# Splitting normalisation from the transposes, and reordering the first-layer and channel-mixer task schedules

A Trainium2 kernel in raw Bass, reviewed for correctness before it was run.

## The reference

~~~python
import numpy as np
import jax
import jax.numpy as jnp
def _softmax(x, axis=-1):
    return jax.nn.softmax(x, axis=axis)
def _gelu(x):
    return jax.nn.gelu(x, approximate=True)
def _silu(x):
    return jax.nn.silu(x)
def _sigmoid(x):
    return jax.nn.sigmoid(x)
def _layernorm(x, axis=-1, eps=1e-05):
    m = jnp.mean(x, axis=axis, keepdims=True)
    v = jnp.var(x, axis=axis, keepdims=True)
    return (x - m) / jnp.sqrt(v + eps)
def _scatter_add(tgt, idx, src, axis=0):
    return tgt.at[idx].add(src)
def _segment_sum(src, seg, n):
    return jax.ops.segment_sum(src, seg, n)
kernel_name = 'mk_hybrid_d1_jaxref_r4_fb9d23'
def setup_inputs(seed: int=0):
    np.random.seed(seed)
    _w = jnp.asarray
    def _L0_attn_a_setup():
        import jax, jax.numpy as jnp
        import numpy as np
        import math
        BATCH, L, D_IN, N_STATE, D_OUT = (16, 512, 256, 256, 256)
        INIT_SCALE = 0.5
        CLAMP = 1000000.0
        LN_EPS = 1e-05
        key = jax.random.key(seed)
        ku, ka, kb, kc = jax.random.split(key, 4)
        u = jax.random.normal(ku, (BATCH, L, D_IN), dtype=jnp.float32)
        A_diag = jax.random.normal(ka, (N_STATE,), dtype=jnp.float32) * 0.1
        Bmat = jax.random.normal(kb, (N_STATE, D_IN), dtype=jnp.float32) * (INIT_SCALE / math.sqrt(D_IN))
        Cmat = jax.random.normal(kc, (D_OUT, N_STATE), dtype=jnp.float32) * (INIT_SCALE / math.sqrt(D_IN))
        Dmat = jnp.zeros((D_OUT, D_IN), dtype=jnp.float32)
        h0 = jnp.zeros((N_STATE,), dtype=jnp.float32)
        ln_gamma = jnp.ones((D_OUT,), dtype=jnp.float32)
        ln_beta = jnp.zeros((D_OUT,), dtype=jnp.float32)
        return {'u': u, 'A_diag': A_diag, 'Bmat': Bmat, 'Cmat': Cmat, 'Dmat': Dmat, 'h0': h0, 'ln_gamma': ln_gamma, 'ln_beta': ln_beta}
    _L0_attn_a_in = _L0_attn_a_setup()
    def _L0_attn_b_setup():
        import jax, jax.numpy as jnp
        import numpy as np
        B, T, C = (64, 64, 256)
        N_HEAD, HEAD_SIZE, KV_RANK = (16, 64, 128)
        BLOCK_SIZE = 64
        key = jax.random.key(seed)
        ks = jax.random.split(key, 5)
        HD = N_HEAD * HEAD_SIZE
        def init(k, shape):
            fan_in = shape[0]
            bound = 1.0 / np.sqrt(fan_in)
            return jax.random.uniform(k, shape, jnp.float32, -bound, bound)
        return {'x': jax.random.normal(ks[0], (B, T, C), jnp.float32), 'w_kv_down': init(ks[1], (C, KV_RANK)), 'w_kv_up': init(ks[2], (KV_RANK, 2 * HD)), 'w_q': init(ks[3], (C, HD)), 'w_out': init(ks[4], (HD, C))}
    _L0_attn_b_in = _L0_attn_b_setup()
    def _L0_ffn_setup():
        import jax, jax.numpy as jnp
        import numpy as np
        DIM = 256
        def _reference_tuple_inner(x, W_r, W_k, W_v, mu_r, mu_k):
            B, T, C = x.shape
            x_prev = jnp.concatenate([jnp.zeros((B, 1, C), x.dtype), x[:, :-1, :]], axis=1)
            xr = mu_r * x + (1.0 - mu_r) * x_prev
            xk = mu_k * x + (1.0 - mu_k) * x_prev
            r = jax.nn.sigmoid(jnp.einsum('btc,dc->btd', xr, W_r))
            k = jnp.einsum('btc,dc->btd', xk, W_k)
            k_act = jnp.square(jax.nn.relu(k))
            out = r * jnp.einsum('btc,dc->btd', k_act, W_v)
            new_state = x[:, -1, :]
            return (out, new_state)
        key = jax.random.key(seed)
        ks = jax.random.split(key, 6)
        B, T, C = (8, 512, DIM)
        x = jax.random.normal(ks[0], (B, T, C), dtype=jnp.float32)
        s = 1.0 / np.sqrt(C)
        W_r = jax.random.uniform(ks[1], (C, C), jnp.float32, -s, s)
        W_k = jax.random.uniform(ks[2], (C, C), jnp.float32, -s, s)
        W_v = jax.random.uniform(ks[3], (C, C), jnp.float32, -s, s)
        mu_r = jax.random.uniform(ks[4], (C,), jnp.float32)
        mu_k = jax.random.uniform(ks[5], (C,), jnp.float32)
        return {'x': x, 'W_r': W_r, 'W_k': W_k, 'W_v': W_v, 'mu_r': mu_r, 'mu_k': mu_k}
    _L0_ffn_in = _L0_ffn_setup()
    _d = {'L0_attn_a_u': _L0_attn_a_in['u'], 'L0_attn_a_A_diag': _L0_attn_a_in['A_diag'], 'L0_attn_a_Bmat': _L0_attn_a_in['Bmat'], 'L0_attn_a_Cmat': _L0_attn_a_in['Cmat'], 'L0_attn_a_Dmat': _L0_attn_a_in['Dmat'], 'L0_attn_a_h0': _L0_attn_a_in['h0'], 'L0_attn_a_ln_gamma': _L0_attn_a_in['ln_gamma'], 'L0_attn_a_ln_beta': _L0_attn_a_in['ln_beta'], 'L0_attn_b_w_kv_down': _L0_attn_b_in['w_kv_down'], 'L0_attn_b_w_kv_up': _L0_attn_b_in['w_kv_up'], 'L0_attn_b_w_q': _L0_attn_b_in['w_q'], 'L0_attn_b_w_out': _L0_attn_b_in['w_out'], 'L0_ffn_W_r': _L0_ffn_in['W_r'], 'L0_ffn_W_k': _L0_ffn_in['W_k'], 'L0_ffn_W_v': _L0_ffn_in['W_v'], 'L0_ffn_mu_r': _L0_ffn_in['mu_r'], 'L0_ffn_mu_k': _L0_ffn_in['mu_k']}
    _x0 = _d['L0_attn_a_u']
    _d['L0_attn_a_u'] = jax.random.normal(jax.random.fold_in(jax.random.key(seed), 1), (2, 2048, 256), dtype=_x0.dtype)
    del _x0
    return _d
def reference(L0_attn_a_u, L0_attn_a_A_diag, L0_attn_a_Bmat, L0_attn_a_Cmat, L0_attn_a_Dmat, L0_attn_a_h0, L0_attn_a_ln_gamma, L0_attn_a_ln_beta, L0_attn_b_w_kv_down, L0_attn_b_w_kv_up, L0_attn_b_w_q, L0_attn_b_w_out, L0_ffn_W_r, L0_ffn_W_k, L0_ffn_W_v, L0_ffn_mu_r, L0_ffn_mu_k):
    def _L0_attn_a_ref(u, A_diag, Bmat, Cmat, Dmat, h0, ln_gamma, ln_beta):
        import jax, jax.numpy as jnp
        import numpy as np
        import math
        BATCH, L, D_IN, N_STATE, D_OUT = (16, 512, 256, 256, 256)
        INIT_SCALE = 0.5
        CLAMP = 1000000.0
        LN_EPS = 1e-05
        a = -jax.nn.softplus(A_diag)
        bu = jnp.einsum('bld,nd->lbn', u, Bmat)
        def step(x, bu_t):
            x = a * x + bu_t
            return (x, x)
        x_init = jnp.broadcast_to(h0, (u.shape[0], h0.shape[0]))
        _, xs = jax.lax.scan(step, x_init, bu)
        y = jnp.einsum('lbn,on->blo', xs, Cmat) + jnp.einsum('bld,od->blo', u, Dmat)
        act = jax.nn.gelu(y, approximate=False)
        mean = jnp.mean(act, axis=-1, keepdims=True)
        var = jnp.var(act, axis=-1, keepdims=True)
        normed = (act - mean) * jax.lax.rsqrt(var + LN_EPS) * ln_gamma + ln_beta
        return jnp.nan_to_num(normed, nan=0.0, posinf=CLAMP, neginf=-CLAMP)
    def _L0_attn_b_ref(x, w_kv_down, w_kv_up, w_q, w_out):
        import jax, jax.numpy as jnp
        import numpy as np
        B, T, C = (64, 64, 256)
        N_HEAD, HEAD_SIZE, KV_RANK = (16, 64, 128)
        BLOCK_SIZE = 64
        Bx, Tx, Cx = x.shape
        HD = N_HEAD * HEAD_SIZE
        latent_kv = x @ w_kv_down
        kv = latent_kv @ w_kv_up
        k, v = (kv[..., :HD], kv[..., HD:])
        k = k.reshape(Bx, Tx, N_HEAD, HEAD_SIZE)
        v = v.reshape(Bx, Tx, N_HEAD, HEAD_SIZE)
        q = (x @ w_q).reshape(Bx, Tx, N_HEAD, HEAD_SIZE)
        scale = HEAD_SIZE ** (-0.5)
        att = jnp.einsum('bqhd,bkhd->bhqk', q, k) * scale
        causal = jnp.tril(jnp.ones((Tx, Tx), dtype=bool))
        att = jnp.where(causal, att, -jnp.inf)
        att = jax.nn.softmax(att, axis=-1)
        y = jnp.einsum('bhqk,bkhd->bqhd', att, v)
        y = y.reshape(Bx, Tx, HD)
        return y @ w_out
    def _L0_ffn_ref(x, W_r, W_k, W_v, mu_r, mu_k):
        import jax, jax.numpy as jnp
        import numpy as np
        DIM = 256
        def _reference_tuple_inner(x, W_r, W_k, W_v, mu_r, mu_k):
            B, T, C = x.shape
            x_prev = jnp.concatenate([jnp.zeros((B, 1, C), x.dtype), x[:, :-1, :]], axis=1)
            xr = mu_r * x + (1.0 - mu_r) * x_prev
            xk = mu_k * x + (1.0 - mu_k) * x_prev
            r = jax.nn.sigmoid(jnp.einsum('btc,dc->btd', xr, W_r))
            k = jnp.einsum('btc,dc->btd', xk, W_k)
            k_act = jnp.square(jax.nn.relu(k))
            out = r * jnp.einsum('btc,dc->btd', k_act, W_v)
            new_state = x[:, -1, :]
            return (out, new_state)
        return _reference_tuple_inner(x, W_r, W_k, W_v, mu_r, mu_k)[0]
    x = L0_attn_a_u
    x = x + _L0_attn_a_ref(_layernorm(x, axis=-1), L0_attn_a_A_diag, L0_attn_a_Bmat, L0_attn_a_Cmat, L0_attn_a_Dmat, L0_attn_a_h0, L0_attn_a_ln_gamma, L0_attn_a_ln_beta)
    x = x + _L0_ffn_ref(_layernorm(x, axis=-1), L0_ffn_W_r, L0_ffn_W_k, L0_ffn_W_v, L0_ffn_mu_r, L0_ffn_mu_k)
    x = x + _L0_attn_b_ref(_layernorm(x, axis=-1), L0_attn_b_w_kv_down, L0_attn_b_w_kv_up, L0_attn_b_w_q, L0_attn_b_w_out)
    x = x + _L0_ffn_ref(_layernorm(x, axis=-1), L0_ffn_W_r, L0_ffn_W_k, L0_ffn_W_v, L0_ffn_mu_r, L0_ffn_mu_k)
    return x
_drawn_inputs = setup_inputs
def setup_inputs(seed=0):
    import zlib
    import numpy as np
    out = dict(_drawn_inputs(seed))
    spreads = {'L0_attn_a_Dmat': (0.0, 0.1),
     'L0_attn_a_h0': (0.0, 0.8),
     'L0_attn_a_ln_gamma': (1.0, 0.2),
     'L0_attn_a_ln_beta': (0.0, 0.1)}
    factors = {'L0_attn_b_w_kv_down': 3.969,
     'L0_attn_b_w_kv_up': 4.249,
     'L0_attn_b_w_q': 8.0,
     'L0_attn_b_w_out': 4.303,
     'L0_ffn_mu_r': 4.636}
    for name, (base, spread) in spreads.items():
        noise = np.random.default_rng([zlib.crc32(name.encode()), seed]).standard_normal(out[name].shape)
        drawn = base * np.exp(spread * noise) if base else spread * noise
        out[name] = jnp.asarray(drawn.astype(out[name].dtype))
    for name, factor in factors.items():
        out[name] = (out[name] * factor).astype(out[name].dtype)
    return out
~~~

## The kernel before

This version passed the check below.

Parts that the change does not touch are left out, as marked.

~~~python
from contextlib import ExitStack
import concourse.bass as bass
from concourse import mybir
ALU = mybir.AluOpType
ACT = mybir.ActivationFunctionType
AX = mybir.AxisListType
F32 = mybir.dt.float32
F32R = mybir.dt.float32r
BF16 = mybir.dt.bfloat16
P = 128
NB, T, C = 2, 2048, 256
CH = C // P
BLK = 512
NBLK = T // BLK
TPB = BLK // P
NT = T // P
NBL = NB * NBLK
NH, DH = 16, 64
NPAIR = NH // 2
RANK = 128
EPS = 1e-5
CLAMP = 1e6
MASKED = -3.0e38
WPC = 2 * P + P + P + C
NPROB = 4
NQ = 4
NKS, NVS = 7, 6
LEAD = 20
MIX = [(1, 0), (1, 1), (0, 0), (0, 1)]
UNITS = [(b, p, j) for b in range(NB) for p in range(NPAIR) for j in range(NBLK)]
NU = len(UNITS)
STATS_BEFORE = {(0, 1, 0): 1, (1, 2, 0): 0}
# ... lines 33 to 41 left out
class Plan:
    def __init__(self):
        self.tasks, self.bank = [], {}
        self.normal, self.stats, self.roots, self.acc = {}, {}, {}, {}
        self.n_normal = self.n_stats = self.n_roots = self.n_acc = self.step = self.turn = 0
        self.count = [0] * 8
        self.in_steps, self.done = False, set()
        self.kinds, self.nth = {}, {}
        self.start, self.step_of = [], {}
        for idx in range(NU):
            self.start.append(len(self.step_of))
            for t in range(TPB * (UNITS[idx][2] + 1)):
                self.step_of[idx, t] = len(self.step_of)
        self.freed = [None] * 8
        self.phases()
    def take(self, task, *groups):
        entries = []
        for g in groups:
            free = [self.freed[b] for b in g if self.freed[b]]
            self.count[g[0]] += 1
            mark = (g[0], self.count[g[0]])
            for b in g:
                self.freed[b] = mark
            entries.append((g, free, mark))
        self.bank[task] = entries
    def any_bank(self, n):
        out = [((self.turn + i) % 8,) for i in range(n)]
        self.turn += n
        return out
    def one_bank(self):
        if self.in_steps:
            return (7,)
        self.turn += 1
        return ((7, 0, 1, 2, 3)[self.turn % 5],)
    def add(self, *task):
        kind = task[0]
        self.tasks.append(task)
        self.normal[task] = self.n_normal
        self.kinds[kind] = self.kinds.get(kind, 0) + 1
        self.nth[task] = self.kinds[kind]
        if kind in ("ssm_front", "turn"):
            self.n_normal += TPB
            self.take(task, *self.any_bank(CH))
        elif kind in ("tail_norm", "att_normal"):
            self.n_normal += 2
        elif kind in ("ssm_states", "ssm_output", "update"):
            self.take(task, *self.any_bank(2))
        elif kind == "products":
            self.take(task, *self.any_bank(4))
        elif kind in ("x_stats", "g_stats"):
            self.stats[task] = self.n_stats
            self.n_stats += 1
        elif kind == "inverse_std":
            self.n_roots += 1
            self.roots[task] = self.n_roots
        elif kind in ("query", "key", "value", "turn_max", "latent", "denominators", "turn_tiles", "project"):
            self.take(task, self.one_bank())
        elif kind == "maximum":
            self.take(task, (5, 6))
        elif kind == "score":
            n = 2 * (self.step_of[task[1:]] % 2)
            self.take(task, (n,), (n + 1,))
        elif kind == "accumulate":
            _, idx, t = task
            x0 = P * max(0, t - TPB * UNITS[idx][2])
            if t:
                self.n_acc += 2 if t == 1 and x0 else 1
            self.acc[idx, t] = self.n_acc
    def seq_stats(self, b, parts):
        out = []
        for i in range(parts):
            piece = [("x_stats", "seq", b, k) for k in range(b * NT + i * NT // parts, b * NT + (i + 1) * NT // parts)]
            if i == parts - 1:
                piece.append(("inverse_std", "seq", b, b * NT, (b + 1) * NT))
            out.append(piece)
        return out
    def add_all(self, tasks):
        for task in tasks:
            self.add(*task)
    def phases(self):
        self.first_layers()
        self.attention()
        self.freed = [None] * 8
        self.channel("b", self.mixer_stats(1, 3, NBLK - 1))
    def mixer_stats(self, b, version, parts):
        return [[(*t, version) for t in piece] for piece in self.seq_stats(b, parts)]
    def first_layers(self):
        def stats(*blocks):
            for k in range(blocks[0] * TPB, (blocks[-1] + 1) * TPB):
                self.add("x_stats", "ssm", 0, k, 0)
            self.add("inverse_std", "ssm", blocks[0], blocks[0] * TPB, (blocks[-1] + 1) * TPB, 0)
        stats(0)
        self.add("ssm_front", 0)
        self.add("ssm_setup")
        stats(*range(1, NBLK))
        self.add("ssm_front", 1)
        self.add("mixer_weights", "a")
        for k in range(NBL + 4):
            tail, mixed, updated = k - 1, k - 2, k - 3
            if k < NBL:
                self.add("ssm_states", k)
            if 0 <= updated < NBL:
                self.add("square", "a", updated)
                self.add("update", "a", updated)
            if 0 <= mixed < NBL:
                self.add("turn", "a", mixed)
                self.add("mix_tokens", "a", mixed)
            if 0 <= tail < NBL:
                self.add("tail_norm", tail * TPB)
            if k < NBL:
                self.add("ssm_output", k)
            if k == 0:
                stats(*range(NBLK, NBL))
            if k + 2 < NBL:
                self.add("ssm_front", k + 2)
            if 0 <= tail < NBL:
                self.add("tail_add", tail * TPB)
                self.add("tail_norm", tail * TPB + 2)
                self.add("tail_add", tail * TPB + 2)
            if 0 <= mixed < NBL:
                self.add("products", "a", mixed)
            for n in range(tail * TPB, (tail + 1) * TPB):
                if 0 <= tail < NBL:
                    self.add("x_stats", "seq", tail // NBLK, n, 1)
            for n in range(k * TPB, (k + 1) * TPB):
                if k < NBL:
                    self.add("g_stats", n)
            if k <= NBL:
                self.add("inverse_std", "round", k, max(0, tail) * TPB, min(k + 1, NBL) * TPB, 0)
            if 0 <= k - 4 < NBLK:
                for n in range((k - 4) * TPB, (k - 3) * TPB):
                    self.add("x_stats", "seq", 0, n, 2)
            if k - 4 == NBLK - 1:
                self.add("inverse_std", "seq", 0, 0, NT, 2)
    def channel(self, w, between):
        between = between + [[]] * (NBL + 1 - len(between))
        self.add("channel_start", w)
        self.add("turn", w, 0)
        self.add("mixer_weights", w)
        self.add("mix_tokens", w, 0)
        self.add("turn", w, 1)
        for i in range(NBL + 1):
            if i < NBL:
                self.add("products", w, i)
            for piece in between[i]:
                self.add_all(piece if isinstance(piece, list) else [piece])
            if i + 1 < NBL:
                self.add("mix_tokens", w, i + 1)
            if i + 2 < NBL:
                self.add("turn", w, i + 2)
            if i < NBL:
                self.add("square", w, i)
            if i:
                self.add("update", w, i - 1)
    def need(self, *task):
        if task in self.done:
            return
        self.done.add(task)
        kind = task[0]
        if kind == "turn_tiles":
            _, b, t = task
            if b:
                self.need("query", self.unit_of(b - 1, NPAIR - 1, t // TPB))
            self.need("att_normal", b, t)
        elif kind == "latent":
            _, b, j = task
            if b:
                self.need("key", self.unit_of(b - 1, NPAIR - 1, j))
                self.need("value", self.unit_of(b - 1, NPAIR - 1, j))
            for t in range(j * TPB, (j + 1) * TPB, 2):
                self.need("turn_tiles", b, t)
        elif kind in ("query", "key", "value"):
            b, p, j = UNITS[task[1]]
            self.need("latent", b, j)
            self.need("load_pair", b * NPAIR + p)
            if kind == "query" and task[1] >= NQ:
                assert ("score", task[1] - NQ, TPB * (UNITS[task[1] - NQ][2] + 1) - 1) in self.done
        elif kind == "maximum":
            _, idx, c, t = task
            self.need("query", idx)
            self.need("key", idx - UNITS[idx][2] + c)
        elif kind == "load_pair" and task[1] >= 2:
            assert ("project", (task[1] - 1) * NBLK - 1, 1) in self.done
        elif kind == "minus_max" and task[1]:
            self.need("turn_max", task[1] - 1)
# ... lines 227 to 242 left out
    def unit_of(b, p, j):
        return (b * NPAIR + p) * NBLK + j
    def fillers(self):
        out, start = [], self.start
        for idx, (b, p, j) in enumerate(UNITS):
# ... lines 248 to 257 left out
            out.append((max(start[first] + 4 if j >= 2 else start[first] - LEAD - 8, at + TPB * j - 14 - early), at + TPB * j - 3 - early, ("value", idx)))
        return sorted(out, key=lambda x: x[:2])
    def attention(self):
        self.freed = [None] * 8
# ... lines 262 to 282 left out
        def filler(latest):
            open_ = sorted((x for x in fillers if x[0] <= s and x[2] not in self.done), key=lambda x: x[1])
            if open_ and open_[0][1] <= latest:
                fillers.remove(open_[0])
# ... lines 287 to 313 left out
        for s in range(0, len(steps) + 2, 2):
            for b in [STATS_BEFORE[UNITS[i]] for i in range(NU) if s == self.start[i] and UNITS[i] in STATS_BEFORE]:
                side += self.mixer_stats(b, 2 if b else 3, NBLK)
            urgent = max([self.start[i] + TPB * (UNITS[i][2] + 1) for i in range(NU) if self.start[i] <= s + 4])
            goal = min(len(maxima), max(urgent, min(s + 2 + LEAD, at + 3)))
# ... lines 319 to 350 left out
def build(nc, u, wA, wF, wKD, wPair, aDiag, h0, gb, mu, out):
    plan = Plan()
    tasks, step_of = plan.tasks, plan.step_of
    with ExitStack() as ctx:
        def sb(where, name, shape, dt=F32):
            return where.enter_context(nc.sbuf_tensor(name, shape, dt))
        def sem(name):
            return ctx.enter_context(nc.semaphore(name))
        scores = ctx.enter_context(nc.psum_tensor("scores", [P, 4, BLK], F32))
        heads_out = ctx.enter_context(nc.psum_tensor("heads_out", [P, BLK], F32))
        two_heads = ctx.enter_context(nc.psum_tensor("two_heads", [P, 2, BLK], F32))
        beside = ctx.enter_context(nc.psum_tensor("beside", [P, BLK], F32))
# ... lines 363 to 365 left out
        def bank(task, i=0):
            return banks[plan.bank[task][i][0][0]]
        def free(task, i=0):
            return [(emptied[b], n) for b, n in plan.bank[task][i][1]]
        def full(task, i=0):
            b, n = plan.bank[task][i][2]
            return filled[b], n
        def empty(task, i=0):
            b, n = plan.bank[task][i][2]
            return emptied[b], n
        x_in = [sem(f"x_in{i}") for i in range(NBL)]
        small_in, wA_in, mu_in, wF_in, kd_in, wP_in, stored = (
            sem(s) for s in ("small_in", "wA_in", "mu_in", "wF_in", "kd_in", "wP_in", "stored"))
        ident_zero, ident_ok, att_fill, att_const, mask_rows = (
            sem(s) for s in ("ident_zero", "ident_ok", "att_fill", "att_const", "mask_rows"))
        bn_stats, bn_aggr, normalised, var_eps, root, rstd_ok = (
            sem(s) for s in ("bn_stats", "bn_aggr", "normalised", "var_eps", "root", "rstd_ok"))
        minus_mean_ok, zeros_ok, soft_v, soft_a, decay_ok = (
            sem(s) for s in ("minus_mean_ok", "zeros_ok", "soft_v", "soft_a", "decay_ok"))
# ... lines 385 to 393 left out
        X = sb(ctx, "X", [P, NB * NT, C])
        ident = sb(ctx, "ident", [P, P])
        ident16 = sb(ctx, "ident16", [P, P], BF16)
        mean_var = sb(ctx, "mean_var", [P, NB * NT, 2])
        stats = sb(ctx, "stats", [P, 4, 6])
        std = sb(ctx, "std", [P, NB * NT])
        rstd = sb(ctx, "rstd", [P, NB * NT])
# ... lines 401 to 404 left out
        def channel_memory(where, w):
            return {"xn": sb(where, f"xnF{w}", [P, 2, TPB, C]), "xT": sb(where, f"xTF{w}", [P, 2, CH, BLK + 1]),
                    "mix": sb(where, f"mix{w}", [P, 2, 2, CH, BLK]), "relu": sb(where, f"relu{w}", [P, CH, BLK]),
                    "kact": sb(where, f"kact{w}", [P, 2, CH, BLK]),
                    "gate": sb(where, f"gate{w}", [P, 2, TPB, C]), "upd": sb(where, f"upd{w}", [P, 2, TPB, C])}
        M = {}
        with ExitStack() as tail_scope:
            gamma_beta = sb(tail_scope, "gamma_beta", [P, 2, C])
            G = sb(tail_scope, "G", [P, NB * NT, C])
# ... lines 414 to 425 left out
            state0 = sb(tail_scope, "state0", [P, CH])
            xn = sb(tail_scope, "xn", [P, 2, TPB, C])
            xT = sb(tail_scope, "xT", [P, 3, CH, BLK])
            xs = sb(tail_scope, "xs", [P, 2, CH, BLK])
            M["a"] = channel_memory(tail_scope, "a")
        with ExitStack() as ph:
# ... lines 432 to 445 left out
            V = [sb(ph, f"V{i}", [P, TPB, P]) for i in range(NVS)]
# ... lines 447 to 456 left out
            maskK_rows = sb(ph, "maskK_rows", [P, 2, P], F32R)
            part_max = sb(ph, "part_max", [P, TPB, 2, NBLK])
            row_max = sb(ph, "row_max", [P, TPB, 2, DH])
            rden = sb(ph, "rden", [P, BLK])
            oT = [sb(ph, f"oT{i}", [P, BLK]) for i in range(2)]
            oT_hi = sb(ph, "oT_hi", [P, BLK], F32R)
            oT_lo = sb(ph, "oT_lo", [P, BLK], F32R)
        with ExitStack() as ph:
            M["b"] = channel_memory(ph, "b")
            wgt["b"] = channel_weights(ph, "b")
        def wp(n, a, z):
            return wP_hi[n % 2][:, a:z], wP_lo[n % 2][:, a:z]
        def unit(idx):
            b, p, j = UNITS[idx]
            return b, b * NPAIR + p, j
        def head(h):
            return slice(h * DH, (h + 1) * DH)
        def last_step(idx):
            return idx, TPB * (UNITS[idx][2] + 1) - 1
        def last_of_pair(idx):
            return last_step(idx // NBLK * NBLK + NBLK - 1)
        def seq_roots(b, version):
            return plan.roots["inverse_std", "seq", b, b * NT, (b + 1) * NT, version]
        def ssm_roots(i):
            a, z = (0, 1) if i == 0 else (1, NBLK) if i < NBLK else (NBLK, NBL)
            return plan.roots["inverse_std", "ssm", a, a * TPB, z * TPB, 0]
        def round_roots(k):
            return plan.roots["inverse_std", "round", k, max(0, k - 1) * TPB, min(k + 1, NBL) * TPB, 0]
        def turn_roots(f, i):
            return round_roots(i + 1) if f == "a" else seq_roots(i // NBLK, 3)
        att_end = ("project", NU - 1, 1)
        def tensor_program(pe):
            w = Waits(pe)
            def product(dst, pairs, first=True, last=True):
                for n, (l, r) in enumerate(pairs):
                    made = pe.matmul(dst, l, r, start=first and n == 0, stop=last and n == len(pairs) - 1)
                return made
            def transposed(task, xn_of):
                for h in range(CH):
                    for s, v in free(task, h):
                        w.wait_ge(s, v)
                    for t in range(TPB):
                        w.wait_ge(normalised, plan.normal[task] + t + 1)
                        w.wait_ge(ident_ok, 2)
                        made = pe.transpose(bank(task, h)[:, t * P:(t + 1) * P], xn_of(t)[:, h * P:(h + 1) * P], ident[:, :])
                    made.then_inc(full(task, h)[0], 1)
            for task in tasks:
                kind = task[0]
                if kind == "ssm_front":
                    i = task[1]
                    transposed(task, lambda t: xn[:, i % 2, t, :])
                elif kind == "ssm_states":
                    i = task[1]
                    w.wait_ge(*empty(("ssm_front", i), 1))
                    w.wait_ge(wA_in, 16)
                    for m in range(CH):
                        for s, v in free(task, m):
                            w.wait_ge(s, v)
                        pairs = [(wA_sb[:, 0, c, m * P:(m + 1) * P], xT[:, i % 3, c, :]) for c in range(CH)]
                        product(bank(task, m), pairs).then_inc(full(task, m)[0], 1)
                elif kind == "ssm_output":
                    i = task[1]
                    s_, x = i % 2, i % 3
                    for m in range(CH):
                        w.wait_ge(*empty(("ssm_states", i), m))
                    for t in range(0, TPB, 2):
                        for s, v in free(task, t // 2):
                            w.wait_ge(s, v)
                        for q in range(2):
                            cols = slice((t + q) * P, (t + q + 1) * P)
                            pairs = [(xT[:, x, c, cols], wA_sb[:, 2, c, :]) for c in range(CH)]
                            pairs += [(xs[:, s_, c, cols], wA_sb[:, 1, c, :]) for c in range(CH)]
                            made = product(bank(task, t // 2)[:, q * C:(q + 1) * C], pairs)
                        made.then_inc(full(task, t // 2)[0], 1)
                elif kind == "channel_start":
                    w.wait_ge(*empty(att_end))
                elif kind == "turn":
                    _, f, i = task
                    transposed(task, lambda t: M[f]["xn"][:, i % 2, t, :])
                elif kind == "products":
                    _, f, i = task
                    wt, mix = wgt[f]["w"], M[f]["mix"][:, i % 2]
                    w.wait_ge(wF_in, 16 if f == "a" else 32)
                    w.wait_ge(ffn[f]["mix"], 4 * i + 2)
                    for m in range(CH):
                        for s, v in free(task, m):
                            w.wait_ge(s, v)
                        pairs = [(wt[:, 1, c, m * P:(m + 1) * P], mix[:, 1, c, :]) for c in range(CH)]
                        product(bank(task, m), pairs).then_inc(full(task, m)[0], 1)
                    w.wait_ge(ffn[f]["mix"], 4 * i + 4)
                    for t0 in range(0, TPB, 2):
                        k = CH + t0 // 2
                        for s, v in free(task, k):
                            w.wait_ge(s, v)
                        for q in range(2):
                            cols = slice((t0 + q) * P, (t0 + q + 1) * P)
                            pairs = [(mix[:, 0, c, cols], wt[:, 0, c, :]) for c in range(CH)]
                            made = product(bank(task, k)[:, q * C:(q + 1) * C], pairs)
                        made.then_inc(full(task, k)[0], 1)
                elif kind == "update":
                    _, f, i = task
                    wt, kact = wgt[f]["w"], M[f]["kact"][:, i % 2]
                    w.wait_ge(ffn[f]["kact"], 2 * i + 2)
                    for t0 in range(0, TPB, 2):
                        for s, v in free(task, t0 // 2):
                            w.wait_ge(s, v)
                        for q in range(2):
                            cols = slice((t0 + q) * P, (t0 + q + 1) * P)
                            pairs = [(kact[:, c, cols], wt[:, 2, c, :]) for c in range(CH)]
                            made = product(bank(task, t0 // 2)[:, q * C:(q + 1) * C], pairs)
# ... lines 567 to 569 left out
                elif kind == "turn_tiles":
                    _, b, t = task
                    for s, v in free(task):
                        w.wait_ge(s, v)
                    w.wait_ge(normalised, plan.normal["att_normal", b, t] + 2)
                    for h in range(CH):
                        for q in range(2):
# ... lines 577 to 683 left out
                elif kind == "denominators":
                    idx = task[1]
                    for s, v in free(task):
                        w.wait_ge(s, v)
                    w.wait_ge(acc_ok, plan.acc[last_step(idx)])
                    for h in range(2):
                        made = pe.matmul(bank(task)[head(h), :], ones[:, :], acc[idx % 2][:, h, :], start=True, stop=True)
# ... lines 691 to 701 left out
        def vector_program(ve):
# ... lines 703 to 707 left out
            def normalise(dst, src, k):
                ve.tensor_scalar(dst, src, mean_var[:, k, 0:1], rstd[:, k:k + 1], ALU.subtract, ALU.mult).then_inc(normalised, 1)
            def tile_stats(task, k, src):
                n = plan.stats[task]
                w.wait_ge(bn_aggr, n - 3)
                w.wait_ge(minus_mean_ok, n_roots)
                if task[-1] == 3:
                    w.wait_ge(normalised, plan.normal[task])
                ve.bn_stats(stats[:, n % 4, :], src).then_inc(bn_stats, 1)
                w.wait_ge(bn_stats, n + 1)
                ve.bn_aggr(mean_var[:, k, :], stats[:, n % 4, :]).then_inc(bn_aggr, 1)
            n_stats = n_roots = 0
            for task in tasks:
                kind = task[0]
                if kind == "x_stats":
# ... lines 723 to 729 left out
                    else:
                        w.wait_ge(*empty(("project", plan.unit_of(b, NPAIR - 1, k % NT // TPB), 1)))
                    tile_stats(task, k, X[:, k, :])
                    n_stats += 1
# ... lines 734 to 738 left out
                elif kind == "inverse_std":
                    a, z, n = task[3], task[4], plan.roots[task]
                    w.wait_ge(bn_aggr, n_stats)
                    ve.tensor_scalar(std[:, a:z], mean_var[:, a:z, 1], EPS, None, ALU.add).then_inc(var_eps, 1)
                    w.wait_ge(root, n)
                    ve.reciprocal(rstd[:, a:z], std[:, a:z]).then_inc(rstd_ok, 1)
                    w.wait_ge(rstd_ok, n)
                    w.wait_ge(normalised, plan.normal[task])
                    ve.scalar_tensor_tensor(out=minus_mean[:, a:z], in0=mean_var[:, a:z, 0], scalar=-1.0, in1=rstd[:, a:z],
                                            op0=ALU.mult, op1=ALU.mult).then_inc(minus_mean_ok, 1)
# ... lines 749 to 762 left out
                elif kind == "ssm_states":
                    i = task[1]
                    s_, j = i % 2, i % NBLK
                    for m in range(CH):
                        w.wait_ge(*full(task, m))
# ... lines 768 to 792 left out
                elif kind == "channel_start":
                    w.wait_ge(*empty(att_end))
                elif kind == "turn":
                    _, f, i = task
                    b, j = divmod(i, NBLK)
                    s_, xT, done = i % 2, M[f]["xT"], ffn[f]
                    w.wait_ge(done["mix"], 4 * (i - 1))
# ... lines 800 to 802 left out
                    else:
                        w.wait_ge(*empty(("turn", f, i - 1), 1))
                        ve.tensor_copy(xT[:, s_, :, 0:1], xT[:, 1 - s_, :, BLK:BLK + 1]).then_inc(done["edge"], 1)
                elif kind == "mix_tokens":
                    _, f, i = task
                    s_, xT, mix, done = i % 2, M[f]["xT"], M[f]["mix"], ffn[f]
# ... lines 809 to 831 left out
                elif kind == "load_pair":
# ... lines 833 to 835 left out
                    if n >= 2:
                        w.wait_ge(*full(("project", (n - 1) * NBLK - 1, 1)))
                    split(wP_hi[s_][:, :], wP_lo[s_][:, :], wP_raw[:, :], wP_hi_ok, wP_ok, n + 1)
                elif kind == "att_normal":
# ... lines 840 to 852 left out
                elif kind == "latent":
                    _, b, j = task
                    cols = slice(j * BLK, (j + 1) * BLK)
                    w.wait_ge(lat_hi_ok, b * NBLK + j + 1)
                    ve.tensor_tensor(lat_lo[:, cols], bank(task), lat_hi[:, cols], ALU.subtract).then_inc(empty(task)[0], 1)
                elif kind == "query":
                    idx = task[1]
                    w.wait_ge(q_hi_ok, plan.nth[task])
                    ve.scalar_tensor_tensor(out=q_lo[idx % NQ][:, :], in0=bank(task), scalar=DH ** -0.5, in1=q_hi[idx % NQ][:, :],
                                            op0=ALU.mult, op1=ALU.subtract).then_inc(empty(task)[0], 1)
                elif kind == "key":
                    idx = task[1]
                    w.wait_ge(k_hi_ok, plan.nth[task])
                    ve.tensor_tensor(k_lo[idx % NKS][:, :], bank(task), k_hi[idx % NKS][:, :], ALU.subtract).then_inc(empty(task)[0], 1)
                elif kind == "maximum":
# ... lines 868 to 873 left out
                    idx = task[1]
                    j = UNITS[idx][2]
                    w.wait_ge(*empty(("maximum", idx, j, TPB - 1)))
                    if idx:
                        w.wait_ge(*full(("turn_max", idx - 1)))
                    else:
                        w.wait_ge(att_fill, 6)
                    ve.reduce_max(row_max[:, :, :, 0:1], part_max[:, :, :, 0:j + 1], AX.X).then_inc(row_max_ok, 1)
                elif kind == "invert":
                    _, idx, i = task
                    cols = slice(i * P, (i + 1) * P)
                    w.wait_ge(*empty(("denominators", idx)))
                    ve.reciprocal(rden[:, cols], rden[:, cols]).then_inc(inverted, 1)
                elif kind == "project":
                    _, idx, half = task
                    b, p, j = UNITS[idx]
                    k = b * NT + j * TPB + 2 * half
                    w.wait_ge(*full(task))
                    if p:
                        w.wait_ge(*empty(("project", idx - NBLK, half)))
                    ve.tensor_tensor(X[:, k:k + 2, :], X[:, k:k + 2, :], bank(task).rearrange("p (t c) -> p t c", c=C), ALU.add).then_inc(empty(task)[0], 1)
        def scalar_program(ac):
            w = Waits(ac)
            def normalise(dst, src, k):
                return ac.activation(dst, src, ACT.Identity, bias=minus_mean[:, k:k + 1], scale=rstd[:, k:k + 1])
            for task in tasks:
                kind = task[0]
                if kind == "inverse_std":
                    a, z, n = task[3], task[4], plan.roots[task]
                    w.wait_ge(var_eps, n)
                    ac.activation(std[:, a:z], std[:, a:z], ACT.Sqrt).then_inc(root, 1)
                elif kind == "ssm_front":
                    i = task[1]
                    w.wait_ge(minus_mean_ok, ssm_roots(i))
                    if i >= 2:
                        w.wait_ge(*full(("ssm_front", i - 2), 1))
                    for t in range(TPB):
                        normalise(xn[:, i % 2, t, :], X[:, i * TPB + t, :], i * TPB + t).then_inc(normalised, 1)
                    for h in range(CH):
                        w.wait_ge(*full(task, h))
                        if i >= 3:
                            w.wait_ge(*full(("ssm_output", i - 3), 1))
                        ac.activation(xT[:, i % 3, h, :], bank(task, h), ACT.Copy).then_inc(empty(task, h)[0], 1)
                elif kind == "ssm_setup":
                    w.wait_ge(soft_v, 2)
                    ac.activation(a_log[:, :], a_abs[:, :], ACT.Exp).then_inc(soft_a, 1)
                    w.wait_ge(soft_a, 1)
                    ac.activation(a_log[:, :], a_log[:, :], ACT.Ln, bias=1.0).then_inc(soft_a, 1)
                elif kind == "ssm_output":
                    i = task[1]
                    for t in range(0, TPB, 2):
                        k = i * TPB + t
                        w.wait_ge(*full(task, t // 2))
                        ac.activation(G[:, k:k + 2, :], bank(task, t // 2).rearrange("p (t c) -> p t c", c=C), ACT.Gelu).then_inc(empty(task, t // 2)[0], 1)
                elif kind == "tail_norm":
                    k = task[1]
                    m = k // 2
                    w.wait_ge(minus_mean_ok, round_roots(k // TPB))
                    w.wait_ge(nan_to_num, m - 1)
                    for q in range(2):
                        normalise(nrm[:, m % 2, q, :], G[:, k + q, :], k + q).then_inc(normalised, 1)
                elif kind == "channel_start":
                    w.wait_ge(*empty(att_end))
                elif kind == "turn":
                    _, f, i = task
                    w.wait_ge(minus_mean_ok, turn_roots(f, i))
                    if i >= 2:
                        w.wait_ge(*full(("turn", f, i - 2), 1))
                    for t in range(TPB):
                        normalise(M[f]["xn"][:, i % 2, t, :], X[:, i * TPB + t, :], i * TPB + t).then_inc(normalised, 1)
                    for h in range(CH):
                        w.wait_ge(*full(task, h))
                        w.wait_ge(ffn[f]["mix"], 4 * (i - 1))
                        w.wait_ge(ffn[f]["mix_old"], 4 * (i - 1))
                        ac.activation(M[f]["xT"][:, i % 2, h, 1:BLK + 1], bank(task, h), ACT.Copy).then_inc(empty(task, h)[0], 1)
                elif kind == "mix_tokens":
                    _, f, i = task
                    w.wait_ge(mu_ok, 1 if f == "a" else 2)
                    if i >= 2:
                        w.wait_ge(*full(("products", f, i - 2), 3))
                    for n, (r, h) in enumerate(MIX):
                        w.wait_ge(*empty(("turn", f, i), h))
                        w.wait_ge(ffn[f]["edge"], i + 1)
                        ac.activation(M[f]["mix"][:, i % 2, r, h, :], M[f]["xT"][:, i % 2, h, 0:BLK], ACT.Copy,
                                      scale=wgt[f]["one_mu"][:, r, h:h + 1]).then_inc(ffn[f]["mix_old"], 1)
                elif kind == "products":
                    _, f, i = task
                    for m in range(CH):
                        w.wait_ge(*full(task, m))
                        w.wait_ge(ffn[f]["kact"], 2 * (i - 1) + m + 1)
                        ac.activation(M[f]["relu"][:, m, :], bank(task, m), ACT.Relu).then_inc(empty(task, m)[0], 1)
                    for t0 in range(0, TPB, 2):
                        k = CH + t0 // 2
                        w.wait_ge(*full(task, k))
                        w.wait_ge(ffn[f]["x_plus_ffn"], 2 * (i - 1))
                        ac.activation(M[f]["gate"][:, i % 2, t0:t0 + 2, :], bank(task, k).rearrange("p (t c) -> p t c", c=C),
                                      ACT.Sigmoid).then_inc(empty(task, k)[0], 1)
                elif kind == "square":
                    _, f, i = task
                    if i >= 2:
                        w.wait_ge(*full(("update", f, i - 2), 1))
                    for m in range(CH):
# ... lines 976 to 979 left out
                elif kind == "turn_tiles":
# ... lines 981 to 983 left out
                    if b:
                        w.wait_ge(*full(("query", plan.unit_of(b - 1, NPAIR - 1, t // TPB))))
                    ac.activation(axT_hi[:, :, cols], bank(task).rearrange("p (h x) -> p h x", h=CH), ACT.Copy).then_inc(att_xT_hi_ok, 1)
                elif kind == "latent":
                    _, b, j = task
                    w.wait_ge(*full(task))
                    if b:
                        w.wait_ge(*full(("key", plan.unit_of(b - 1, NPAIR - 1, j))))
                        w.wait_ge(*full(("value", plan.unit_of(b - 1, NPAIR - 1, j))))
                    ac.activation(lat_hi[:, j * BLK:(j + 1) * BLK], bank(task), ACT.Copy).then_inc(lat_hi_ok, 1)
                elif kind == "query":
# ... lines 995 to 1017 left out
                elif kind == "score":
# ... lines 1019 to 1021 left out
                    if step >= NPROB:
                        old, was = list(step_of)[step - NPROB]
                        w.wait_ge(weighed, step - NPROB + 1)
                        w.wait_ge(acc_ok, plan.acc[old, max(was, 1)])
                    for h in range(2):
                        w.wait_ge(*full(task, h))
# ... lines 1028 to 1045 left out
        def gpsimd_program(po):
# ... lines 1047 to 1053 left out
            for task in tasks:
                kind = task[0]
                if kind == "tail_norm":
                    k = task[1]
                    m = k // 2
                    two = nrm[:, m % 2, :, :]
                    w.wait_ge(normalised, plan.normal[task] + 2)
                    w.wait_ge(small_in, 48)
                    po.tensor_tensor(two, two, gamma_beta[:, 0:1, :].broadcast_to([P, 2, C]), ALU.mult).then_inc(act_gamma, 1)
# ... lines 1063 to 1093 left out
                elif kind == "accumulate":
# ... lines 1095 to 1109 left out
                    else:
                        w.wait_ge(acc_ok, plan.acc[idx, t - 1])
                        po.tensor_tensor(total[:, :, x0:], total[:, :, x0:], new[:, :, x0:], ALU.add).then_inc(acc_ok, 1)
                elif kind == "scale_out":
# ... lines 1114 to 1161 left out
def kernel(L0_attn_a_u, L0_attn_a_A_diag, L0_attn_a_Bmat, L0_attn_a_Cmat, L0_attn_a_Dmat, L0_attn_a_h0,
# ... lines 1163 to 1172 left out
    HD = NH * DH
# ... lines 1174 to 1188 left out
    args = [nc.dram_tensor(k, v.shape, mybir.dt.from_np(v.dtype), kind="ExternalInput").ap() for k, v in arrays.items()]
    out = nc.dram_tensor("out", (NB * T, C), F32, kind="ExternalOutput").ap()
# ... lines 1191 to 1194 left out
~~~

## The change

The ScalarE normalisation of a block becomes its own task (`ssm_normal`, `turn_normal`), separate from the transposes and the PSUM copies (`ssm_front`, `turn`). It can then be placed earlier, so that TensorE finds its transpose inputs ready. In the first layers, `square` moves next to its `products`, and both `tail_norm` tasks run before the `tail_add` tasks. In the channel mixer, normalisation runs three blocks ahead and `mix_tokens` is issued before `products`, so ScalarE and VectorE work under the matmuls.

~~~diff
--- before.py
+++ after.py
@@ -78,10 +78,11 @@
         self.tasks.append(task)
         self.normal[task] = self.n_normal
         self.kinds[kind] = self.kinds.get(kind, 0) + 1
         self.nth[task] = self.kinds[kind]
-        if kind in ("ssm_front", "turn"):
+        if kind in ("ssm_normal", "turn_normal"):
             self.n_normal += TPB
+        elif kind in ("ssm_front", "turn"):
             self.take(task, *self.any_bank(CH))
         elif kind in ("tail_norm", "att_normal"):
             self.n_normal += 2
         elif kind in ("ssm_states", "ssm_output", "update"):
@@ -130,37 +131,43 @@
             for k in range(blocks[0] * TPB, (blocks[-1] + 1) * TPB):
                 self.add("x_stats", "ssm", 0, k, 0)
             self.add("inverse_std", "ssm", blocks[0], blocks[0] * TPB, (blocks[-1] + 1) * TPB, 0)
         stats(0)
+        self.add("ssm_normal", 0)
         self.add("ssm_front", 0)
         self.add("ssm_setup")
         stats(*range(1, NBLK))
+        self.add("ssm_normal", 1)
         self.add("ssm_front", 1)
         self.add("mixer_weights", "a")
         for k in range(NBL + 4):
             tail, mixed, updated = k - 1, k - 2, k - 3
             if k < NBL:
                 self.add("ssm_states", k)
+            if 0 <= mixed < NBL:
+                self.add("turn_normal", "a", mixed)
             if 0 <= updated < NBL:
-                self.add("square", "a", updated)
                 self.add("update", "a", updated)
             if 0 <= mixed < NBL:
                 self.add("turn", "a", mixed)
                 self.add("mix_tokens", "a", mixed)
             if 0 <= tail < NBL:
                 self.add("tail_norm", tail * TPB)
+                self.add("tail_norm", tail * TPB + 2)
+            if k == 0:
+                stats(*range(NBLK, NBL))
+            if k + 2 < NBL:
+                self.add("ssm_normal", k + 2)
             if k < NBL:
                 self.add("ssm_output", k)
-            if k == 0:
-                stats(*range(NBLK, NBL))
             if k + 2 < NBL:
                 self.add("ssm_front", k + 2)
             if 0 <= tail < NBL:
                 self.add("tail_add", tail * TPB)
-                self.add("tail_norm", tail * TPB + 2)
                 self.add("tail_add", tail * TPB + 2)
             if 0 <= mixed < NBL:
                 self.add("products", "a", mixed)
+                self.add("square", "a", mixed)
             for n in range(tail * TPB, (tail + 1) * TPB):
                 if 0 <= tail < NBL:
                     self.add("x_stats", "seq", tail // NBLK, n, 1)
             for n in range(k * TPB, (k + 1) * TPB):
@@ -175,23 +182,27 @@
                 self.add("inverse_std", "seq", 0, 0, NT, 2)
     def channel(self, w, between):
         between = between + [[]] * (NBL + 1 - len(between))
         self.add("channel_start", w)
-        self.add("turn", w, 0)
         self.add("mixer_weights", w)
-        self.add("mix_tokens", w, 0)
-        self.add("turn", w, 1)
+        for i in range(2):
+            self.add("turn_normal", w, i)
+            self.add("turn", w, i)
+        self.add("turn_normal", w, 2)
         for i in range(NBL + 1):
+            if i == 0:
+                self.add("mix_tokens", w, 0)
+            if i + 1 < NBL:
+                self.add("mix_tokens", w, i + 1)
             if i < NBL:
                 self.add("products", w, i)
+                self.add("square", w, i)
             for piece in between[i]:
                 self.add_all(piece if isinstance(piece, list) else [piece])
-            if i + 1 < NBL:
-                self.add("mix_tokens", w, i + 1)
             if i + 2 < NBL:
                 self.add("turn", w, i + 2)
-            if i < NBL:
-                self.add("square", w, i)
+            if i + 3 < NBL:
+                self.add("turn_normal", w, i + 3)
             if i:
                 self.add("update", w, i - 1)
     def need(self, *task):
         if task in self.done:
@@ -490,22 +501,22 @@
             def product(dst, pairs, first=True, last=True):
                 for n, (l, r) in enumerate(pairs):
                     made = pe.matmul(dst, l, r, start=first and n == 0, stop=last and n == len(pairs) - 1)
                 return made
-            def transposed(task, xn_of):
+            def transposed(task, normal, xn_of):
                 for h in range(CH):
                     for s, v in free(task, h):
                         w.wait_ge(s, v)
                     for t in range(TPB):
-                        w.wait_ge(normalised, plan.normal[task] + t + 1)
+                        w.wait_ge(normalised, plan.normal[normal] + t + 1)
                         w.wait_ge(ident_ok, 2)
                         made = pe.transpose(bank(task, h)[:, t * P:(t + 1) * P], xn_of(t)[:, h * P:(h + 1) * P], ident[:, :])
                     made.then_inc(full(task, h)[0], 1)
             for task in tasks:
                 kind = task[0]
                 if kind == "ssm_front":
                     i = task[1]
-                    transposed(task, lambda t: xn[:, i % 2, t, :])
+                    transposed(task, ("ssm_normal", i), lambda t: xn[:, i % 2, t, :])
                 elif kind == "ssm_states":
                     i = task[1]
                     w.wait_ge(*empty(("ssm_front", i), 1))
                     w.wait_ge(wA_in, 16)
@@ -531,9 +542,9 @@
                 elif kind == "channel_start":
                     w.wait_ge(*empty(att_end))
                 elif kind == "turn":
                     _, f, i = task
-                    transposed(task, lambda t: M[f]["xn"][:, i % 2, t, :])
+                    transposed(task, ("turn_normal", f, i), lambda t: M[f]["xn"][:, i % 2, t, :])
                 elif kind == "products":
                     _, f, i = task
                     wt, mix = wgt[f]["w"], M[f]["mix"][:, i % 2]
                     w.wait_ge(wF_in, 16 if f == "a" else 32)
@@ -901,15 +912,17 @@
                 if kind == "inverse_std":
                     a, z, n = task[3], task[4], plan.roots[task]
                     w.wait_ge(var_eps, n)
                     ac.activation(std[:, a:z], std[:, a:z], ACT.Sqrt).then_inc(root, 1)
-                elif kind == "ssm_front":
+                elif kind == "ssm_normal":
                     i = task[1]
                     w.wait_ge(minus_mean_ok, ssm_roots(i))
                     if i >= 2:
                         w.wait_ge(*full(("ssm_front", i - 2), 1))
                     for t in range(TPB):
                         normalise(xn[:, i % 2, t, :], X[:, i * TPB + t, :], i * TPB + t).then_inc(normalised, 1)
+                elif kind == "ssm_front":
+                    i = task[1]
                     for h in range(CH):
                         w.wait_ge(*full(task, h))
                         if i >= 3:
                             w.wait_ge(*full(("ssm_output", i - 3), 1))
@@ -933,15 +946,17 @@
                     for q in range(2):
                         normalise(nrm[:, m % 2, q, :], G[:, k + q, :], k + q).then_inc(normalised, 1)
                 elif kind == "channel_start":
                     w.wait_ge(*empty(att_end))
-                elif kind == "turn":
+                elif kind == "turn_normal":
                     _, f, i = task
                     w.wait_ge(minus_mean_ok, turn_roots(f, i))
                     if i >= 2:
                         w.wait_ge(*full(("turn", f, i - 2), 1))
                     for t in range(TPB):
                         normalise(M[f]["xn"][:, i % 2, t, :], X[:, i * TPB + t, :], i * TPB + t).then_inc(normalised, 1)
+                elif kind == "turn":
+                    _, f, i = task
                     for h in range(CH):
                         w.wait_ge(*full(task, h))
                         w.wait_ge(ffn[f]["mix"], 4 * (i - 1))
                         w.wait_ge(ffn[f]["mix_old"], 4 * (i - 1))
~~~

## The check

The check is the build for the chip, then a run in the instruction-level simulator with its race detector on. The run must end, and the outputs must be finite and agree with the reference within bounds. The ways it can end:

A. it passes
B. a data race: two accesses to the same memory (SBUF, PSUM or DRAM) that nothing orders, a PSUM bank conflict among them
C. a semaphore race: a wait that different increments can meet, or an increment or clear that is not ordered with a wait and can change what the wait sees
D. deadlock or hang: instructions wait on each other for ever, whether the build finds the cycle, the simulator stops, or the run times out
E. NaN or inf turns up in an output or on the way
F. wrong values: finite, but they differ from the reference by more than the check allows
G. a read of memory that was never written or still holds another tile's data, or an access out of bounds
H. the build refuses the kernel: no space, an operand or instruction that the hardware rules do not allow, or a check of the builder such as low-precision accumulation
I. the chip stops the program with an error

## The review, before the run

Every engine walks the same `tasks` list in order. The waits therefore cannot close a cycle if each increment comes from an earlier task, or from an earlier stage of the same task. The change moves tasks, so each moved wait has to be checked against the new order.

**Least trusted place: `turn_normal` in `channel("b", ...)`.**
- The mixer statistics of sequence 1 arrive through `between`, built by `self.mixer_stats(1, 3, NBLK - 1)`, a line the diff leaves alone. With NBLK = 4 that is three pieces, run in trips i = 0, 1 and 2. Only the last piece, in trip 2, carries `("inverse_std", "seq", 1, NT, 2*NT, 3)`.
- Blocks 4 to 7 belong to sequence 1. ScalarE's `turn_normal` has `w.wait_ge(minus_mean_ok, turn_roots(f, i))`, and for f = "b" this is `seq_roots(i // NBLK, 3)`.
- Before the change, block 4 was normalised inside `turn` 4, which trip 2 adds (`i + 2`) after `between[2]`. The three pieces fitted that distance exactly.
- Now blocks 0 to 2 are normalised in the prologue, and `if i + 3 < NBL: self.add("turn_normal", w, i + 3)` puts block 4 in trip 1. That is one trip before its `inverse_std`.
- Root numbers: 3 `ssm`, 9 `round` (k = 0..8), 1 `seq` 0 version 2, 2 during attention, then this one as number 16. ScalarE waits for `minus_mean_ok` >= 16 while 15 have been issued.
- Number 16 comes from VectorE after `w.wait_ge(root, n)`. `root` is incremented by ScalarE's Sqrt in the same `inverse_std` task, which lies behind the blocked `turn_normal` in ScalarE's own program.
- VectorE has further blocks. Its trip-2 `mix_tokens` 3 should need `mix_old` from ScalarE. The version-3 `x_stats` of trip 2 wait on `normalised` up to `plan.normal[task]`, which now counts block 4's four normalisations. No other engine can break the cycle.

**Checked and found sound**
- `normalised` counts: `n_normal` now rises at the `*_normal` tasks, and `transposed` uses `plan.normal[normal]` with matching keys.
- `xn` slots: `turn_normal` i waits for `full(("turn", f, i - 2), 1)`, and `ssm_normal` does the same with `ssm_front`. Both come earlier in the list, prologue block 2 included.
- PSUM banks: the tasks that call `take` keep their relative order in both phases, so rotation and `free`/`full`/`empty` marks are unchanged.
- `xT` and edge: `turn` i+2 waits for `mix` and `mix_old` >= 4(i+1). ScalarE has already passed `edge` >= i+2 in `mix_tokens` i+1. Turn 1 before mix 0 is harmless, because slot 0 is not rewritten until turn 2.
- `mix` slots: `mix_tokens` i+1 waits for `products` i−1, from the previous trip.
- `relu` and `kact`: `products` i waits for `square` i−1, and `square` i waits for `update` i−2. Both are earlier in either phase.
- `gate`: `x_plus_ffn` >= 2(i−1) needs `update` i−2, also earlier.
- `nrm`: the second `tail_norm` needs `nan_to_num` >= 2·tail, supplied by the previous block. `round_roots` also orders it after that block's adds.
- First-layer statistics: `stats(4..7)` precedes `ssm_normal` 2. `turn_normal` "a" k−2 needs round k−1, which is complete in the list. `rstd` rewrites stay behind ScalarE's reads through `root`.
- Numerics, shapes and dtypes are untouched.

The first layers and attention should run through. The program then stops in the second channel mixer, before block 4 of eight is normalised. A race in the unseen VectorE or GpSimd parts is the only rival, and nothing moved points to one.

Chances: A 2%, B 2%, C 1%, D 93%, E 0.5%, F 0.5%, G 0.5%, H 0.4%, I 0.1%.

Forecast: D

## The result

The version deadlocked.

~~~text
DeadlockException: Deadlock detected!
simulate(): machine quiescent with 41 timeline(s) still parked — deadlock:
  core 0 I-102: parked on SemWait { wait: SyncWait { sync_type: semaphore, id: 165, ant_name: Some("x_plus_ffn_b"), wait_mode: sem_ge_imm, wait_value: Some(4), wait_reg: None }, receive_overhead_ns: 0 }
  core 0 I-18716: parked on DeviceAcquire { device: Engine { engine: PE, component: WAIT_STAGE }, role: OTHER, parts: DeviceParts { mask: 65535, mode: 0 } }
  core 0 I-18716: parked on SemWait { wait: SyncWait { sync_type: semaphore, id: 138, ant_name: Some("normalised"), wait_mode: sem_ge_imm, wait_value: Some(145), wait_reg: None }, receive_overhead_ns: 29 }
  core 0 I-18718: parked on DeviceAcquire { device: Engine { engine: PE, component: WAIT_STAGE }, role: OTHER, parts: DeviceParts { mask: 65535, mode: 0 } }
  core 0 I-18720: parked on DeviceAcquire { device: Engine { engine: PE, component: WAIT_STAGE }, role: OTHER, parts: DeviceParts { mask: 65535, mode: 0 } }
  core 0 I-18722: parked on DeviceAcquire { device: Engine { engine: PE, component: WAIT_STAGE }, role: OTHER, parts: DeviceParts { mask: 65535, mode: 0 } }
  core 0 I-18724: parked on DeviceAcquire { device: Engine { engine: PE, component: WAIT_STAGE }, role: OTHER, parts: DeviceParts { mask: 65535, mode: 0 } }
  core 0 I-18725: parked on DeviceAcquire { device: Engine { engine: PE, component: WAIT_STAGE }, role: OTHER, parts: DeviceParts { mask: 65535, mode: 0 } }
  core 0 I-18726: parked on DeviceAcquire { device: Engine { engine: PE, component: WAIT_STAGE }, role: OTHER, parts: DeviceParts { mask: 65535, mode: 0 } }
  core 0 I-18727: parked on DeviceAcquire { device: Engine { engine: PE, component: WAIT_STAGE }, role: OTHER, parts: DeviceParts { mask: 65535, mode: 0 } }
  core 0 I-22527: parked on SemWait { wait: SyncWait { sync_type: semaphore, id: 161, ant_name: Some("mix_old_b"), wait_mode: sem_ge_imm, wait_value: Some(13), wait_reg: None }, receive_overhead_ns: 7 }
  core 0 I-22529: parked on DeviceAcquire { device: Engine { engine: DVE, component: WAIT_STAGE }, role: OTHER, parts: DeviceParts { mask: 65535, mode: 0 } }
  core 0 I-22531: parked on DeviceAcquire { device: Engine { engine: DVE, component: WAIT_STAGE }, role: OTHER, parts: DeviceParts { mask: 65535, mode: 0 } }
  core 0 I-22533: parked on DeviceAcquire { device: Engine { engine: DVE, component: WAIT_STAGE }, role: OTHER, parts: DeviceParts { mask: 65535, mode: 0 } }
  core 0 I-22535: parked on DeviceAcquire { device: Engine { engine: DVE, component: WAIT_STAGE }, role: OTHER, parts: DeviceParts { mask: 65535, mode: 0 } }
[cut]
~~~

## The repair

A later version passed the same check. Against the failing version:

~~~diff
--- before.py
+++ after.py
@@ -117,19 +117,19 @@
             out.append(piece)
         return out
     def add_all(self, tasks):
         for task in tasks:
             self.add(*task)
     def phases(self):
         self.first_layers()
         self.attention()
         self.freed = [None] * 8
-        self.channel("b", self.mixer_stats(1, 3, NBLK - 1))
+        self.channel("b", self.mixer_stats(1, 3, 2))
     def mixer_stats(self, b, version, parts):
         return [[(*t, version) for t in piece] for piece in self.seq_stats(b, parts)]
     def first_layers(self):
         def stats(*blocks):
             for k in range(blocks[0] * TPB, (blocks[-1] + 1) * TPB):
                 self.add("x_stats", "ssm", 0, k, 0)
             self.add("inverse_std", "ssm", blocks[0], blocks[0] * TPB, (blocks[-1] + 1) * TPB, 0)
         stats(0)
         self.add("ssm_normal", 0)
~~~

## Why

The fault is a schedule distance that changed in one place and not in the other. `channel` now has, near the end of each trip, `if i + 3 < NBL:` and `self.add("turn_normal", w, i + 3)`. `phases` still passes `self.mixer_stats(1, 3, NBLK - 1)`, which is three pieces for trips 0, 1 and 2. Only the last piece holds sequence 1's `inverse_std`.

**Where the tasks stand.**
- Trip 1 of `channel("b", ...)` ends with `turn 3`, `turn_normal 4` and `update 0`.
- Trip 2 begins with `mix_tokens 3`, `products 2` and `square 2`. Then comes `between[2]` with the `inverse_std`, then `turn 4`.

**The root number.** Block 4 belongs to sequence 1, so its `turn_normal` waits for `minus_mean_ok` at `seq_roots(1, 3)`. The earlier roots are 3 for `ssm`, 9 for `round` and 1 for sequence 0 version 2, with 2 more from `STATS_BEFORE` during attention. That makes 15, so the wait is for 16.

**The cycle.**
- ScalarE stands at `turn_normal 4`, late in trip 1. The increment it needs is in VectorE's `inverse_std`, in the middle of trip 2.
- VectorE stands at `mix_tokens 3`, at the head of trip 2 and ahead of that `inverse_std`. The message shows `mix_old_b` waiting for 13. ScalarE increments it four times per `mix_tokens`, so 13 is the first increment of block 3.
- ScalarE's `mix_tokens 3` lies behind `turn_normal 4` in its own program. Each engine therefore waits for a later task of the other.

**TensorE agrees.** Normalisations before this phase are 32 for `ssm_normal`, 32 for `turn_normal` "a", 32 for `tail_norm` and 32 for `att_normal`, or 128. Blocks 0 to 3 bring the count to 144. The parked wait on `normalised` for 145 is thus the first transpose of `turn 4`. The wait of `x_plus_ffn_b` for 4 fits too, since `update 1` is added in trip 2.

Reordering `mix_tokens` is not the root. The `x_stats` of the third piece wait on `plan.normal[task]`, which is 148 there and includes block 4's own four normalisations. With `mix_tokens` put back after `between`, VectorE would stop at those instead (not run).

**The repair.** Its only changed line is `self.channel("b", self.mixer_stats(1, 3, 2))`.
- Sixteen tiles now go out as eight in trip 0 and eight in trip 1. The `inverse_std` sits in trip 1, before `turn 3` and `turn_normal 4`.
- ScalarE meets its Sqrt, and VectorE its `minus_mean_ok` increment, earlier in the task list than the first wait for 16.
- The version 3 waits on `normalised` become 140 in trip 0 and 144 in trip 1, both supplied by earlier tasks.

This is a cure: no wait was removed, the `normalised` thresholds fell because their tasks now stand earlier in the list, and the producer was put ahead of its consumer.

The tool output is cut and shows no ScalarE wait. The VectorE body of `mix_tokens` is left out. ScalarE's place and the holder of `mix_old_b` are therefore inferred from counts and list order.

## On a chip

It would very probably hang on a chip as well, because the semaphore waits are part of the program and each engine runs its own instruction stream. The Trainium skill's page "Debugging Trainium Hangs" lists an unsatisfiable set of semaphore waits as a cause of hangs. No chip run is shown.

## The review in hindsight

The review was right. The step that decided it was comparing two distances: "one trip before its `inverse_std`" for block 4, against three pieces that "fitted that distance exactly" before the change. It then counted the roots and found the wait for 16 with 15 issued.

The review's first cycle runs through `w.wait_ge(root, n)`, and that cycle is real: ScalarE's Sqrt lies behind `turn_normal` 4 in its own program. VectorE does not get that far in the run. The message puts it earlier, at `mix_old_b` for 13, which is `mix_tokens 3`. The review named that wait only as a further block, with "should need", because the VectorE lines are left out. The printed order of trip 2 puts `mix_tokens` before `between[2]`, so it could have been placed as the first stop. The conclusion does not depend on it.

## What to carry to other kernels

When a change issues a consumer one trip earlier, find every producer whose trip was chosen to match the old distance, including counts passed in from a caller that the change does not touch. In hand-synchronised programs where all engines walk one task list, check that each wait's increment comes from an earlier task or an earlier stage of the same task, and check the first block that crosses to a new batch or sequence separately. Counting the semaphore value at that block finds the late producer, here 16 wanted against 15 issued. That the sixteenth increment needs a Sqrt behind the wait in ScalarE's own program then shows the deadlock before any run.
